# A change to a kernel

A Trainium2 kernel in raw Bass. Each change is traced through the code before it is run; then its result is given, and at the end why.

## The kernel

This version passes the check below. Parts that the changes do not touch are left out, as marked.

~~~python
import itertools
from contextlib import ExitStack
import concourse.bass as bass
from concourse import mybir
F32 = mybir.dt.float32
BF16 = mybir.dt.bfloat16
F32R = mybir.dt.float32r
# ... lines 8 to 13 stand in the diff
AX_X = mybir.AxisListType.X
P = 128
TILES = 8
SLOTS = 4
WIN = 128
CHUNK = 256
# ... lines 20 to 22 left out
DENSE = ((0, 15), (29, 44), (58, 73), (84, 91))
SUPER = 15
SPAN = 12
NARROW = 32
STRIPS = 4
HALVES = TILES // STRIPS
BLOCKS = 7
# ... lines 30 to 35 stand in the diff
    HID = w1.shape[1]
    DH, HT = D // P, HID // P
    HP = HT // 2
    GE = TILES * P
    NG = -(-E // GE)
    TAIL = E - (NG - 1) * GE
    NWIN = -(-N // WIN)
    NCOL = max(N, NWIN * WIN) + WIN
    NB = -(-N // P)
    NCH = N // CHUNK
    REM = N - NCH * CHUNK
    BPC = CHUNK // P
    REMB = N - (NB - 1) * P
    HB = 8
# ... lines 50 to 53 left out
    ND = len(DENSE)
    DG = [g1 - g0 for g0, g1 in DENSE]
    DT = [n * TILES for n in DG]
    NSG = [-(-n // SUPER) for n in DT]
    G0, T0, S0 = ([sum(n[:d]) for d in range(ND + 1)] for n in (DG, DT, NSG))
    NT, NS, MSG = T0[ND], S0[ND], max(NSG)
    STEP = ND * NB
    assert all(g1 < NG for g0, g1 in DENSE) and 4 < NSG[0] and MSG <= 8
    SPARSE = [k for k in range(NG) if not any(g0 <= k < g1 for g0, g1 in DENSE)]
# ... lines 63 to 68 stand in the diff
    LATER = range(1, 4)
    STEPS_AT = {a: [[] for _ in range(NSP)] for a in LATER}
    BETWEEN = {a: [] for a in LATER}
    for a in LATER:
        for d in range(ND):
            g0, b0 = (ENDS[d - 1] + 1, 0) if d else (0, BEGUN[a])
# ... lines 75 to 82 left out
    def retire_plan(added, pairs):
# ... lines 84 to 90 left out
        at, when = [[] for _ in range(last + 1)], 0
# ... lines 92 to 96 left out
    def bounds(added, at):
        when = {c: t for t, cs in enumerate(at) for c in cs}
        least, most = [], []
        for k in range(NG):
            here = min(int((k + 0.5) * GE * N / E) // CHUNK, NCH)
            gone = [c for c in when if when[c] < added[k]]
            least.append(max([CHUNK * (c + 1) for c in gone if c < here], default=0))
# ... lines 104 to 139 stand in the diff
    with ExitStack() as ctx:
        def sb(name, shape, dt=F32):
            return ctx.enter_context(nc.sbuf_tensor(name, shape, dt))
        def sem(name):
            return ctx.enter_context(nc.semaphore(name))
        ps = ctx.enter_context(nc.psum_tensor("ps", [P, 8, 512], F32))
        iota = sb("iota", [P, P])
        iotap = sb("iotap", [P, 1])
        ident = sb("ident", [P, P])
# ... lines 149 to 161 left out
        offs = sb("offs", [1, NT], I32)
        bases = sb("bases", [1, NS], I32)
# ... lines 164 to 169 left out
        acc = sb("acc", [P, DH, NCOL])
        ring = sb("ring", [P, SLOTS, TILES, D])
        hot = sb("hot", [P, 2, TILES, NARROW])
        place = sb("place", [P, 2, HALVES, WIN])
        strips = sb("strips", [P, 2, HALVES * D])
        counts = sb("counts", [P, 2, HALVES], BF16)
# ... lines 176 to 181 stand in the diff
        bnmv = sb("bnmv", [P, HT, 2])
        bntmp = sb("bntmp", [P, 3, HT])
# ... lines 184 to 186 left out
        us = sb("us", [P, 2, DH, CHUNK])
# ... lines 188 to 193 left out
        relx = sb("relx", [P, TILES])
        u_at = [0]
# ... lines 196 to 212 stand in the diff
        rowt = part(vreg, 2 * P + 2 * NT)[0:1, :]
# ... lines 214 to 217 left out
        ownrows = part(vreg, 2 * BPC * D).rearrange("p (u b d) -> p u b d", u=2, b=BPC)
        yt = part(vreg, BPC * D).rearrange("p (b d) -> p b d", b=BPC)
# ... lines 220 to 233 stand in the diff
        spare = hs[0:NG, :, :, :].rearrange("p b m n -> p (b m n)")
        dst_i, src_i = spare[:, 0:GE].bitcast(I32), spare[:, GE:2 * GE].bitcast(I32)
# ... lines 236 to 243 stand in the diff
                for i in range(3)]
        shift_f = vreg[0:NG, 4 * GE:SETUP]
# ... lines 246 to 268 left out
        s_pad = sem("s_pad")
# ... lines 270 to 272 left out
        s_degl = sem("s_degl")
# ... lines 274 to 279 left out
        s_bm = sem("s_bm")
# ... lines 281 to 286 stand in the diff
        s_step = sem("s_step")
        s_dacc = sem("s_dacc")
        aggs = [{
            "rows": [sem(f"s_rows{a}_{q}") for q in range(SLOTS)],
            "hot": sem(f"s_hot{a}"),
            "strip": sem(f"s_strip{a}"),
            "kept": sem(f"s_kept{a}"),
            "sum": sem(f"s_sum{a}"),
            "acc": sem(f"s_acc{a}"),
# ... lines 296 to 315 left out
        gx = {k: sem(f"s_x{k}") for k in ("src", "tab", "oh", "gm", "rows", "hot", "sum", "acc", "go")}
        NCH1 = NCH + 1
        STATS_AT = list(range(NG - 2 - HT, NG - 2))
        WELL = max(sum(AT0[:STATS_AT[0]], [])) + 1
# ... lines 320 to 352 left out
        def wait(eng, s, n):
            if not isinstance(n, int) or n > 0:
                eng.wait_ge(s, n)
# ... lines 356 to 381 left out
        MORDER = [NCH, NCH - 1] + list(range(NCH - 1))
# ... lines 383 to 392 left out
                eng.wait_ge(s["rem"], s["remzero"] + 16)
# ... lines 394 to 400 stand in the diff
            eng.dma_start(t[most:NG - 1, :], e[most * GE:at].rearrange("(g e) -> g e", e=GE)).then_inc(landed, 16)
            eng.dma_start(t[NG - 1:NG, 0:TAIL], e[at:E].rearrange("(a e) -> a e", a=1)).then_inc(landed, 16)
        def load_own(eng, a, s, r, c):
            u = r % 2
            wait(eng, s["tt"], s["zero"] + r - 1)
# ... lines 406 to 438 left out
        def _(sp):
            sp.wait_ge(s_const, 1)
            load_edges(sp, src_i, src, s_edge[0])
            sp.dma_start(w1_s, w1.rearrange("(h p) n -> p h n", p=P)).then_inc(s_wts, 16)
            for l in range(3):
                sp.dma_start(wraw[l], wl[l].rearrange("(h p) n -> p h n", p=P)).then_inc(s_wts, 16)
            for i, v in enumerate((b1, gamma, beta)):
                sp.dma_start(bnrow[i * HT:(i + 1) * HT, :], v.rearrange("(m p) -> m p", p=P)).then_inc(s_wts, 16)
            for i, v in enumerate((b2, *bl)):
                sp.dma_start(bias_bc[:, i, :], v.rearrange("(a n) -> a n", a=1).to_broadcast([P, D])).then_inc(s_wts, 16)
            sp.wait_ge(s_edgef, 1)
# ... lines 450 to 467 stand in the diff
                    if 0 < c < NCH:
                        store_hidden(sp, fast[0], c - 1)
            sp.wait_ge(aggs[0]["acc"], NG)
# ... lines 471 to 478 stand in the diff
                    store_rows(sp, 0, mlps, r - 1, MORDER[r - 1])
            store_rows(sp, 0, mlps, NCH, MORDER[NCH])
            tabled(sp, mlps)
            for a in range(1, 4):
                if a > 1:
                    sp.wait_ge(s_done, a)
# ... lines 485 to 498 left out
        def _(pool):
# ... lines 500 to 508 left out
            for i, row in enumerate((LEAST, MOST)):
                k = 0
                while k < NG:
# ... lines 512 to 514 left out
                    pool.memset(least[:, i, k:e], float(row[k]))
# ... lines 516 to 532 stand in the diff
            for r, c in enumerate(MORDER):
                if r > 1:
                    pool.wait_ge(mlps["relu"], (r - 1) * HT)
# ... lines 536 to 545 left out
        def _(act):
            def roots(a, s, r, n):
                rows, nb = min(n, P), len(blocks(n))
# ... lines 549 to 551 left out
            def scale_rows(a, s, r, c):
# ... lines 553 to 555 left out
                wait(act, s["tb"][u], s["tbzero"][u] + 16 * (r // 2))
# ... lines 557 to 560 left out
            def keep_strips(a, i):
                g = aggs[a]
                wait(act, g["sum"], i - 1)
                if a == 0:
# ... lines 565 to 573 stand in the diff
                wait(act, s["hst"][u], c // 2 * 16)
# ... lines 575 to 578 left out
            def general(a):
# ... lines 580 to 594 left out
                with act.Fori(0, NG) as k:
                    act.wait_ge(gx["gm"], (k + base) * NB + 1)
                    act.dma_start(srcx, src_d[bass.ds(k, 1), :].to_broadcast([P, GE])).then_inc(gx["src"], 16)
                    for m in range(NROW):
                        act.wait_ge(gx["gm"], (k + base) * NB + (m * HB + 1))
                        at = m * HB * P
# ... lines 601 to 605 left out
                for c in range(NCH + 1):
# ... lines 607 to 611 left out
                    else:
# ... lines 613 to 615 left out
                        else:
# ... lines 617 to 622 stand in the diff
                else:
# ... lines 624 to 628 left out
            for l in range(3):
                act.wait_ge(s_wtp, l + 1)
                act.copy(wt_s[:, l, :, :], halves(ps[:, 2 + l, :], D)).then_inc(s_wtc, 1)
# ... lines 632 to 641 stand in the diff
                    keep_hidden(fast[0], c)
# ... lines 643 to 662 left out
            def widen(k):
                n, bl = k // BLOCKS, k % BLOCKS
# ... lines 665 to 671 left out
            def feed(k, stored_by):
                n, bl = k // BLOCKS, k % BLOCKS
# ... lines 674 to 726 left out
        def _(pe):
# ... lines 728 to 742 left out
            for l in range(3):
                for ih in range(DH):
                    for oh in range(DH):
                        at = ih * D + oh * P
# ... lines 747 to 749 left out
            pe.transpose(ps[:, 7, 0:3 * HT], bnrow[:, :], ident[0:3 * HT, 0:3 * HT]).then_inc(s_wtp, 1)
            pe.wait_ge(s_wtc, 4)
            def tile_keys():
# ... lines 753 to 759 stand in the diff
                        for j in range(TILES):
                            at = T0[d] + j * DG[d]
# ... lines 762 to 768 left out
            def sums(bank, rows, hots, signal):
                for h in range(DH):
                    for j in range(TILES):
                        ins = pe.matmul(bank[:, h * WIN:(h + 1) * WIN], rows[:, j, h * P:(h + 1) * P], hots[:, j, :],
                                        start=(j == 0), stop=(j == TILES - 1))
                ins.then_inc(signal, 1)
# ... lines 775 to 792 stand in the diff
            def group_sums(a, i):
# ... lines 794 to 815 stand in the diff
                wait(pe, s["owned"], z + r)
                if a == 0:
                    wait(pe, s["hs"], c * HP)
                for b, rows in blocks(size(c)):
                    for h in range(DH):
                        at = h * CHUNK + b * P
# ... lines 822 to 845 left out
            def general(a):
                s = slow[a]
                def rows_by_source(k, m, n, start, stop):
                    pe.wait_ge(gx["tab"], (k * NROW + (m + 1)) * 16)
                    for b in range(n):
                        pe.wait_ge(gx["oh"], k * NB + (m * HB + b + 1))
                        rows = REMB if stop else P
# ... lines 853 to 860 left out
                    pe.sem_inc(gx["sum"])
                base = a * NG
                with pe.Fori(0, NG) as n:
# ... lines 864 to 871 left out
                    with pe.Fori(0, NWIN) as w:
                        pe.wait_ge(gx["hot"], k * NWIN + w + 1)
                        pe.wait_ge(gx["acc"], k * NWIN + w + 1)
# ... lines 875 to 877 left out
                for c in range(NCH + 1):
                    transpose_own(a, s, c, c)
                    if a == 0:
# ... lines 881 to 890 stand in the diff
                if k == 0:
                    tile_keys()
                if k == 2:
# ... lines 894 to 904 stand in the diff
                u = r % 2
                wait(pe, mlps["v"], (r - 2) * STEPS[0] + 1 if r > 1 else 0)
                for b, rows in blocks(size(c)):
                    for m in range(HT):
                        if b == 0:
                            pe.wait_ge(mlps["relu"], r * HT + m + 1)
# ... lines 911 to 913 left out
            def dense_step(a, d, b):
                k = step_of(a, d, b)
                n, bl = k // BLOCKS, k % BLOCKS
# ... lines 917 to 962 left out
        def _(dve):
# ... lines 964 to 983 left out
            for u in range(HALVES):
                at = 2 + 2 * TILES + u * STRIPS
# ... lines 986 to 1011 left out
            def tile_rows(step):
                dve.wait_ge(s_kt, 1)
                for i, t in enumerate((lot, keyt)):
# ... lines 1015 to 1021 stand in the diff
                        ins = dve.tensor_copy(t[:, T0[d]:T0[d + 1]].rearrange("p (g j) -> p j g", j=TILES),
                                              ps[0:1, 6 + i, T0[d]:T0[d + 1]].rearrange("p (j g) -> p j g", g=DG[d]))
                ins.then_inc(s_kt, 1)
# ... lines 1025 to 1031 stand in the diff
                dve.tensor_tensor(wide, tops, lows, ALU.subtract)
                dve.tensor_tensor(less, lows, tops, ALU.subtract)
# ... lines 1034 to 1042 left out
                step(dve.tensor_reduce(worst[:, 2 * LIMITS:2 * LIMITS + 1], worst[:, LIMITS:2 * LIMITS], AX_X, ALU.max))
                step(dve.tensor_scalar(early[:, :], worst[:, 2 * LIMITS:2 * LIMITS + 1], 0.5, None, ALU.is_lt))
# ... lines 1045 to 1056 stand in the diff
                    skip_runtime_bounds_check_because="the row is cut to these bounds where it is made")
                return starts
            def make_hot(a, i, k):
                g = aggs[a]
                wait(dve, g["sum"], i - 1)
                dve.tensor_tensor(hot[:, i % 2, :, :], rel[:, k, :].unsqueeze(2).to_broadcast([P, TILES, NARROW]),
                                  iota[:, 0:NARROW].unsqueeze(1).to_broadcast([P, TILES, NARROW]), ALU.is_equal)
                dve.tensor_tensor(place[:, i % 2, :, :], shift[:, k, :].unsqueeze(2).to_broadcast([P, HALVES, WIN]),
                                  iota[:, :].unsqueeze(1).to_broadcast([P, HALVES, WIN]), ALU.is_equal).then_inc(g["hot"], 1)
            def add_group(a, i, k):
                g = aggs[a]
# ... lines 1068 to 1095 stand in the diff
                dve.wait_ge(*adds)
                to = acc[:, :, cols(c)]
                dve.tensor_tensor(to, to, halves(ps[:, OWNBANK[0], :], size(c)), ALU.add).then_inc(s["owned"], 1)
# ... lines 1099 to 1106 left out
            def keep_stats():
                for e in range(2):
                    at = stats[:, :, WELL - 1, 3 * e:3 * e + 3]
# ... lines 1110 to 1123 left out
            def rows_done(a, s, r, c):
                K, u, n = STEPS[a], r % 2, size(c)
                rows, bs = min(n, P), blocks(n)
# ... lines 1127 to 1162 left out
                if a == 0:
                    wait(dve, s["tb"][u], s["tbzero"][u] + 16 * (r // 2))
# ... lines 1165 to 1168 left out
            def general(a):
                s, base = slow[a], a * NG
# ... lines 1171 to 1176 stand in the diff
                def at_source(k, b):
                    dve.wait_ge(gx["gm"], k * NB + b + 1)
                    dve.tensor_scalar(ohx, srcx, pcur[:, :], None, ALU.is_equal).then_inc(gx["oh"], 1)
                    dve.wait_ge(gx["oh"], k * NB + b + 1)
                    dve.tensor_scalar(pcur[:, :], pcur[:, :], float(P), None, ALU.add)
                    dve.drain()
                with dve.Fori(0, NG) as n:
                    k = n + base
                    dve.wait_ge(gx["src"], k * 16 + 16)
# ... lines 1186 to 1189 left out
                    dve.wait_ge(gx["gm"], k * NB + (NB + 1))
                    dve.tensor_copy(rows_x, ps[:, :, 0:D]).then_inc(gx["rows"], 1)
                    dve.tensor_copy(relx[:, :], dstt[:, bass.ds(n, 1), :].rearrange("p g t -> p (g t)"))
                    dve.drain()
                    with dve.Fori(0, NWIN) as w:
                        one_hot(hotx, relx[:, :]).then_inc(gx["hot"], 1)
# ... lines 1196 to 1202 stand in the diff
                        hidden_in(s, c, (gx["acc"], (base + NG) * NWIN + 1))
                        for pr in range(HP):
# ... lines 1205 to 1210 left out
                            keep_stats()
                    else:
# ... lines 1213 to 1219 stand in the diff
            dve.wait_ge(s_const, 3)
# ... lines 1221 to 1232 stand in the diff
                    step(dve.drain())
# ... lines 1234 to 1244 left out
                for c in AT0[k]:
                    if c != AT0[k][0]:
                        hidden_in(fast[0], c, (aggs[0]["acc"], k + 1))
                    for pr in range(HP):
                        hidden_out(fast[0], c, pr)
# ... lines 1250 to 1255 stand in the diff
                    begin_stats(STATS_AT.index(k)).then_inc(s_bn, 1)
                if k == NG - 2:
                    dve.wait_ge(s_bn, HT)
# ... lines 1259 to 1264 stand in the diff
                ins = dve.bn_aggr(bnmv[:, m, :], stats[:, m, WELL - 1:NCH1, :].rearrange("p c s -> p (c s)"))
# ... lines 1266 to 1272 left out
            step(dve.tensor_tensor(bntmp[:, 0, :], bnmv[:, :, 0], b1_c, ALU.add))
# ... lines 1274 to 1279 stand in the diff
            step(dve.reciprocal(dinv[:, :], degroot[:, :]))
            dve.wait_ge(s_bst, 16 * NS)
            for r, c in enumerate(MORDER):
                rows_done(0, mlps, r, c)
            for a in range(1, 4):
                s, r, done = fast[a], 0, (a - 1) * NS
                make_hot(a, 0, SPARSE[0])
                for i, k in enumerate(SPARSE):
# ... lines 1288 to 1292 left out
                    if i in ENDS:
# ... lines 1294 to 1298 left out
                        for n, g in enumerate(order_g):
                            if g == 1:
                                dve.wait_ge(s_dacc, done + n)
                            to = acc[:, :, bass.ds(starts[g], P)]
# ... lines 1303 to 1330 left out
~~~

## The check

Each version is built for the chip and then run in the instruction-level simulator with its race detector on. The run must end, and the outputs must be finite and agree with the reference within bounds. A version can fail by a data race, a semaphore race, a deadlock, NaN or inf, wrong values, a read of memory that it has not written, or a refusal by the build. The simulator fills memory that was never written with NaN and refuses most reads of bytes that still belong to an earlier tile. The race detector takes semaphore waits and drains, with what follows from them, as order. Queue order serves between TensorE's matmuls and transposes, except in the row-tile case below; on another engine it does not order a compute instruction's write after an earlier compute instruction's read, whatever the distance. It also counts as data races, when nothing orders them, two engines on one PSUM bank and 32-partition quadrant, reads included; two matmuls from different row tiles of one tiling mode into one bank and quadrant; and two Pool instructions in which different Q7 cores both read or both write the same 16 partitions, the cores being counted from each operand's start partition. A wait on an engine's compute instruction covers its earlier compute instructions. Most reads of SBUF or PSUM bytes last written under another tensor's name are refused, padding included.

## Change 1, to the kernel above

~~~diff
--- before.py
+++ after.py
@@ -8,6 +8,7 @@
 FP16 = mybir.dt.float16
 I32 = mybir.dt.int32
 U8 = mybir.dt.uint8
+U16 = mybir.dt.uint16
 U32 = mybir.dt.uint32
 ALU = mybir.AluOpType
 ACT = mybir.ActivationFunctionType
@@ -30,6 +31,8 @@
 HALVED = 2
 UPPER = -4096
 FRONT = 4
+PARTS = 2
+FAR = 1000
 def gnn_kernel(nc, x, src, dst, w1, b1, gamma, beta, w2, b2, wl, bl, out):
     N, D = x.shape
     E = src.shape[0]
@@ -63,6 +66,26 @@
     NSP = len(SPARSE)
     EVERY = list(range(NG))
     DLOADS = NB // BLOCKS
+    QD = ND - 1
+    QN = NSG[QD]
+    QGROUPS = list(range(*DENSE[QD]))
+    GATH0 = [k for k in range(NG) if k not in QGROUPS]
+    QSTART, QLEN = 14, 16
+    QFIRST = [QSTART + r * (QLEN + 1) for r in range(QN)]
+    counted = [q0 + QLEN // 2 for q0 in QFIRST][:len(QGROUPS) - QN]
+    ORD, UNIT, QSUMS = [], [], []
+    for n, k in enumerate(GATH0):
+        UNIT.append(len(ORD))
+        ORD.append(k)
+        if n - QLEN + 1 in QFIRST:
+            QSUMS.append(len(ORD))
+        if n - QLEN + 1 in QFIRST or n in counted:
+            ORD.append(QGROUPS[len(ORD) - len(UNIT)])
+    assert sorted(ORD) == list(range(NG)) and len(QSUMS) == QN
+    QSTEPS_AT = [[] for _ in range(NG)]
+    for q in range(QN * NB):
+        QSTEPS_AT[UNIT[QFIRST[q // NB] + q % NB * QLEN // NB]].append(q)
+    XSPLIT_AT = {UNIT[3 + b // 2]: list(range(b, min(b + 2, NB))) for b in range(0, NB, 2)}
     ENDS = [9, 23, 37, NSP - 8]
     BEGUN = [0, 7, 14, 14]
     CLOSING = {i: 1 for i in range(NSP - 6, NSP - 1)}
@@ -104,36 +127,44 @@
             most.append(min([CHUNK * c for c in gone if c > here], default=PAD_DST))
             assert here not in gone
         return least, most
-    added0 = EVERY
+    added0 = [ORD.index(k if k not in QGROUPS else QGROUPS[0] - 1) for k in range(NG)]
+    assert QSUMS[-1] <= added0[QGROUPS[0]]
     added1 = [SPARSE.index(k) if k in SPARSE else 1 + ENDS[[g0 <= k < g1 for g0, g1 in DENSE].index(True)]
               for k in range(NG)]
     assert max(added1) == NSP - 1
     AT0, AT1 = retire_plan(added0, NG), retire_plan(added1, NSP - 4)
     bound0, bound1 = bounds(added0, AT0), bounds(added1, AT1)
-    LEAST = [max(a, b) for a, b in zip(bound0[0], bound1[0])]
-    MOST = [min(a, b) for a, b in zip(bound0[1], bound1[1])]
+    MID = [(k + 0.5) * GE * N / E for k in range(NG)]
+    LEAST = [max(a, b, int(m) - FAR) for a, b, m in zip(bound0[0], bound1[0], MID)]
+    MOST = [min(a, b, int(m) + FAR) for a, b, m in zip(bound0[1], bound1[1], MID)]
+    assert (2 * FAR * E / N / GE + 3) * GE < 65536
     ORDER0 = [c for cs in AT0 for c in cs]
     ORDER1 = [c for cs in AT1 for c in cs]
     assert ORDER0 == list(range(NCH + 1)) and sorted(ORDER1) == ORDER0
     EARLY_AT, LATE_AT = [[] for _ in range(NG)], [[] for _ in range(NG)]
-    FIRST, LAST = [], []
-    for d in range(ND):
-        for g in range(NSG[d]):
-            k, e = (2 + n * (NG - 3) // NS for n in (S0[d] + g, S0[d] + g + 1))
-            t0, t1 = T0[d] + g * SUPER, T0[d] + min(DT[d], (g + 1) * SUPER)
-            FIRST.append(t0)
-            LAST.append(t1 - 1)
-            at = t0
-            for here, n in ((LATE_AT[k], 5), (EARLY_AT[k + 1], 3), (LATE_AT[k + 1], 3)) if e - k == 3 else (
-                    (LATE_AT[k], 4), (EARLY_AT[k + 1], 2), (LATE_AT[k + 1], 2), (EARLY_AT[k + 2], 2), (LATE_AT[k + 2], 2)):
-                here += range(at, min(at + n, t1 - 1))
-                at = min(at + n, t1 - 1)
-            EARLY_AT[e - 1] += range(at, t1)
+    BORD = [*range(S0[QD], S0[QD + 1]), *range(S0[QD])]
+    FIRST, LAST, SEQ = [], [], []
+    for n, sg in enumerate(BORD):
+        d = max(d for d in range(ND) if S0[d] <= sg)
+        t0 = T0[d] + (sg - S0[d]) * SUPER
+        tiles = min(DT[d] - (sg - S0[d]) * SUPER, SUPER)
+        k, e = (2 + m * (len(GATH0) - 3) // NS for m in (n, n + 1))
+        at, end = len(SEQ), len(SEQ) + tiles
+        SEQ += range(t0, t0 + tiles)
+        FIRST.append(at)
+        LAST.append(end - 1)
+        for here, m in (((LATE_AT[UNIT[k]], 5), (EARLY_AT[UNIT[k + 1]], 3), (LATE_AT[UNIT[k + 1]], 3)) if e - k == 3 else
+                ((LATE_AT[UNIT[k]], 4), (EARLY_AT[UNIT[k + 1]], 2), (LATE_AT[UNIT[k + 1]], 2),
+                 (EARLY_AT[UNIT[k + 2]], 2), (LATE_AT[UNIT[k + 2]], 2))):
+            here += range(at, min(at + m, end - 1))
+            at = min(at + m, end - 1)
+        EARLY_AT[UNIT[e - 1]] += range(at, end)
     BUILD_AT = [a + b for a, b in zip(EARLY_AT, LATE_AT)]
-    assert sum(BUILD_AT, []) == list(range(NT))
+    assert sum(BUILD_AT, []) == list(range(NT)) == sorted(SEQ)
     x1_d = nc.dram_tensor("x1_d", (N, D), F32).ap()
     tables = [nc.dram_tensor(f"table{i}_d", (N, D), F32).ap() for i in range(2)]
     parts = [nc.dram_tensor(f"parts{i}_d", (NB * P, HALVED * D), F32).ap() for i in range(2)]
+    xparts = nc.dram_tensor("xparts_d", (NB * P, HALVED * D), F32).ap()
     h_d = nc.dram_tensor("h_d", ((NCH + 1) * P, HT * CHUNK), F32).ap()
     ad_d = nc.dram_tensor("ad_d", (ND, P, MSG, NB * P), U8).ap()
     src_d = nc.dram_tensor("src_d", (NG, GE), F32).ap()
@@ -176,6 +207,7 @@
         placeb = sb("placeb", [P, 2, HALVES, WIN], BF16)
         shift = sb("shift", [P, NG, HALVES])
         deg = sb("deg", [NB, P])
+        deg16 = sb("deg16", [NB, P], U16)
         degsum = sb("degsum", [P, NB])
         degroot = sb("degroot", [P, NB])
         dinv = sb("dinv", [P, NB])
@@ -196,17 +228,18 @@
         def part(region, n):
             u_at[0] += n
             return region[:, u_at[0] - n:u_at[0]]
-        NBP = NB + NB % 2
+        NBP = -(-NB // PARTS) * PARTS
         TB = 6
         JW = NBP * SPAN
         SETUP = 4 * GE + HALVES * P
         BUILD = max(SETUP, NBP * P // 4 + TB * (P // 2) + TB * (JW // 2))
-        VCOLS = max(BUILD + P // 2 + JW // 2 + 2 * P + 2 * NT, (2 * HALVED + 7) * BPC * D)
+        VCOLS = max(BUILD + P // 2 + JW // 2 + 2 * P + 2 * NT, (2 * HALVED + 7) * BPC * D, NWIN * WIN)
         vreg = sb("vreg", [P, VCOLS])
         u_at[0] = 0
         ablk = part(vreg, NBP * P // 4).bitcast(U8).rearrange("p (b n) -> p b n", n=P)
         lohot = part(vreg, TB * (P // 2)).bitcast(BF16).rearrange("p (s n) -> p s n", s=TB)
         jhot = part(vreg, TB * (JW // 2)).bitcast(BF16).rearrange("p (s n) -> p s n", s=TB)
+        degx = vreg[0:1, 0:NWIN * WIN]
         u_at[0] = BUILD
         iotal = part(vreg, P // 2).bitcast(FP16)
         iotaj = part(vreg, JW // 2).bitcast(FP16)
@@ -220,14 +253,20 @@
         assert u_at[0] <= VCOLS
         rel_f, lo_f, key_f, hi_f = (vreg[0:NG, i * GE:(i + 1) * GE] for i in range(4))
         mask_f = us[0:NG, :, :, :].rearrange("p s h n -> p (s h n)")
-        DEGC = -(-NCOL // 8) * 8
+        DEGC = -(-NCOL // 2)
         ACOLS = MSG * BLOCKS * P // 4
         BCOLS = BLOCKS * HALVED * D
         KCOLS = DEGC + DH * HID + HT * (NCH + 1) * 6
-        UCOLS = max(KCOLS + 2 * HT * CHUNK, 2 * ACOLS + BCOLS + 2 * MSG * P)
+        UCOLS = max(KCOLS + 2 * HT * CHUNK, 2 * ACOLS + BCOLS)
+        wide = sb("wide", [P, 2, MSG, P], F32R)
+        wflat = wide[:, :, :, :].rearrange("p u s n -> p (u s n)")
+        QROWS = HALVED * D
+        hq = wflat[:, 0:3 * QROWS].rearrange("p (s n) -> p s n", s=3)
+        wideq = wflat[:, 3 * QROWS:3 * QROWS + 2 * P].rearrange("p (u n) -> p u n", u=2)
+        abq = sb("abq", [P, 2, BLOCKS * P], U8)
         u_at[0] = 0
         with nc.sbuf_tensor("ureg", [P, UCOLS], F32) as ureg:
-            degrow = part(ureg, DEGC)
+            degrow = part(ureg, DEGC).bitcast(U16)
             w1_s = part(ureg, DH * HID).rearrange("p (h n) -> p h n", h=DH)
             stats = part(ureg, HT * (NCH + 1) * 6).rearrange("p (m c s) -> p m c s", m=HT, s=6)
             hs = part(ureg, 2 * HT * CHUNK).rearrange("p (u m n) -> p u m n", u=2, m=HT)
@@ -236,8 +275,7 @@
         dst_f, src_f = spare[:, 2 * GE:3 * GE], spare[:, 3 * GE:4 * GE]
         abuf = [sb("abuf0", [P, MSG, BLOCKS * P], U8)]
         hbuf = sb("hbuf", [P, BLOCKS, HALVED * D], F32R)
-        wide = sb("wide", [P, 2, MSG, P], F32R)
-        assert ACOLS + BCOLS + 2 * MSG * P <= KCOLS
+        assert ACOLS + BCOLS <= KCOLS
         abuf.append(sb("abuf1", [P, MSG, BLOCKS * P], U8))
         RAW = 3 * DH * D
         wraw = [acc[:, 1, NCOL - RAW + i * DH * D:NCOL - RAW + (i + 1) * DH * D].rearrange("p (h d) -> p h d", h=DH)
@@ -281,6 +319,15 @@
         s_ba = sem("s_ba")
         s_bz = sem("s_bz")
         s_bst = sem("s_bst")
+        s_xq = [sem(f"s_xq{i}") for i in range(2)]
+        s_xd = sem("s_xd")
+        s_xst = [sem(f"s_xst{i}") for i in range(2)]
+        s_ql = [sem(f"s_ql{i}") for i in range(2)]
+        s_qr = [sem(f"s_qr{i}") for i in range(3)]
+        s_qw = sem("s_qw")
+        s_qstep = sem("s_qstep")
+        s_dega = sem("s_dega")
+        s_degx = sem("s_degx")
         s_ld = [sem(f"s_ld{i}") for i in range(2)]
         s_rl = [sem(f"s_rl{i}") for i in range(2)]
         s_wide = sem("s_wide")
@@ -394,7 +441,16 @@
         SOURCE = (x, tables[0], tables[1], tables[0])
         COUNT = DH * WIN + WIN
         OWNBANK = (1, 0, 0, 0)
-        BUILDBANK = (2, 6)
+        STRIPBANK, SUMBANK, QBANK = (2, 4, 4, 4), (3, 5, 5, 5), 4
+        KEYBANK = (0, 4)
+        FREE = (0, 1)
+        def built(t):
+            return ps[:, 5 + t % 2:7 + t % 2, 0:JW // PARTS]
+        def xrows(b):
+            return REMB if b == NB - 1 else P
+        def xsplit(b):
+            at = b % 2 * HALVED * D
+            return us[:, :, :, :].rearrange("p u h n -> p (u h n)")[:, at:at + HALVED * D]
         def load_edges(eng, t, e, landed):
             most, at = (NG - 1) // 16 * 16, (NG - 1) * GE
             eng.dma_start(t[0:most, :], e[0:most * GE].rearrange("(g e) -> g e", e=GE)).then_inc(landed, 16)
@@ -450,18 +506,24 @@
             sp.dma_start(src_d[:, :], src_f).then_inc(s_srcst, 16)
             def store_block(g):
                 sp.wait_ge(s_ba, LAST[g] + 1)
-                d = max(d for d in range(ND) if S0[d] <= g)
-                sp.dma_start(ad_d[d, :, g - S0[d], :],
+                d = max(d for d in range(ND) if S0[d] <= BORD[g])
+                sp.dma_start(ad_d[d, :, BORD[g] - S0[d], :],
                              ablk[:, 0:NB, :].rearrange("p b n -> p (b n)")).then_inc(s_bst, 16)
             sp.wait_ge(s_key, KEYS)
             load_own(sp, 0, fast[0], 0, 0)
             sp.wait_ge(s_bz, 1)
-            for t in parts:
+            for t in (*parts, xparts):
                 sp.dma_start(t[N:NB * P, :], vreg[0:P - REMB, 0:HALVED * D]).then_inc(s_pad, 16)
-            for k in EVERY:
+            for k in range(NG):
+                for b in XSPLIT_AT.get(k, ()):
+                    wait(sp, s_xst[b % 2], b // 2 * 16)
+                    sp.dma_start(xsplit(b)[0:xrows(b), D:HALVED * D], x[b * P:b * P + xrows(b), :]).then_inc(s_xq[b % 2], 16)
                 for t in BUILD_AT[k]:
                     if t in LAST:
                         store_block(LAST.index(t))
+                for b in XSPLIT_AT.get(k, ()):
+                    sp.wait_ge(s_xd, 2 * b + 2)
+                    sp.dma_start(xparts[b * P:b * P + xrows(b), :], xsplit(b)[0:xrows(b), :]).then_inc(s_xst[b % 2], 16)
                 for c in AT0[k]:
                     if c < NCH:
                         load_own(sp, 0, fast[0], c + 1, c + 1)
@@ -471,8 +533,8 @@
             sp.wait_ge(s_done, 1)
             sp.dma_start(w2_s, w2.rearrange("(m p) n -> p m n", p=P)).then_inc(s_w2, 16)
             full = (NB - 1) * P
-            sp.dma_start(deg[0:NB - 1, :], degrow[0:1, 0:full]).then_inc(s_degl, 16)
-            sp.dma_start(deg[NB - 1:NB, 0:N - full], degrow[0:1, full:N]).then_inc(s_degl, 16)
+            sp.dma_start(deg16[0:NB - 1, :], degrow[0:1, 0:full]).then_inc(s_degl, 16)
+            sp.dma_start(deg16[NB - 1:NB, 0:N - full], degrow[0:1, full:N]).then_inc(s_degl, 16)
             for r, c in enumerate(MORDER):
                 load_residual(sp, x, 0, mlps, r, c)
                 if r > 0:
@@ -516,17 +578,19 @@
                     k = e
             for n, v in enumerate(LIMIT):
                 pool.memset(limits[:, n:n + 1], float(v))
+            pool.memset(deg16[:, :], 0.0)
             pool.memset(deg[:, :], 0.0).then_inc(s_const, 1)
             def gather(a, table, groups):
                 g = aggs[a]
                 for i, k in enumerate(groups):
-                    wait(pool, g["strip"], i + 1 - SLOTS)
+                    if i >= SLOTS:
+                        pool.wait_ge(g["strip"], (i - SLOTS if a else UNIT[i - SLOTS]) + 1)
                     for j in range(TILES):
                         at = bass.IndirectOffsetOnAxis(ap=idx[:, k, j:j + 1].bitcast(U32), axis=0)
                         pool.indirect_dma_start(out=ring[:, i % SLOTS, j, :], out_offset=None, in_=table[0:N, :],
                                                 in_offset=at).then_inc(g["rows"][i % SLOTS], 16)
             pool.wait_ge(s_idx, 2)
-            gather(0, x, EVERY)
+            gather(0, x, GATH0)
             pool.wait_ge(fast[0]["hst"][0], 16 * (NCH // 2))
             pool.wait_ge(fast[0]["hst"][1], 16 * (NCH // 2 - 1))
             pool.wait_ge(s_done, 1)
@@ -565,9 +629,13 @@
                     act.wait_ge(g["hot"], i + 1)
                     act.copy(placeb[:, i % 2, :, :], place[:, i % 2, :, :])
                 act.wait_ge(g["strip"], i + 1)
-                ins = act.copy(strips[:, i % 2, :], ps[:, 4, :])
+                if a > 0 or i in UNIT:
+                    ins = act.copy(strips[:, i % 2, :], ps[:, STRIPBANK[a], :])
+                elif i in QSUMS:
+                    act.wait_ge(s_qstep, (QSUMS.index(i) + 1) * NB)
+                    act.copy(strips[:, i % 2, :], ps[:, QBANK, :])
                 if a == 0:
-                    ins = act.copy(counts[:, i % 2, :], ps[:, 5, COUNT:COUNT + HALVES])
+                    ins = act.copy(counts[:, i % 2, :], ps[:, SUMBANK[0], COUNT:COUNT + HALVES])
                 ins.then_inc(g["kept"], 1)
             def keep_hidden(s, c):
                 u, n = c % 2, size(c)
@@ -617,6 +685,11 @@
                             scale_rows(a, s, c, c)
                         store_rows(act, a, s, c, c)
                 if a == 0:
+                    act.wait_ge(gx["acc"], NG * NWIN + 1)
+                    full = (NB - 1) * P
+                    act.dma_start(deg[0:NB - 1, :], degx[0:1, 0:full]).then_inc(s_degx, 16)
+                    act.dma_start(deg[NB - 1:NB, 0:N - full], degx[0:1, full:N]).then_inc(s_degx, 16)
+                    act.wait_ge(s_degx, 32)
                     act.wait_ge(s["hst"][0], 16 * (NCH // 2))
                     act.wait_ge(s["hst"][1], 16 * (NCH // 2 - 1))
                     act.wait_ge(s["hs"], NCH1 * HP)
@@ -632,10 +705,39 @@
             act.wait_ge(s_wtp, 4)
             act.copy(bncol[:, :], ps[:, 7, 0:3 * HT]).then_inc(s_wtc, 1)
             act.wait_ge(s_srcst, 16)
-            for k in EVERY:
+            def quick_sources(n):
+                r, c = n // DLOADS, n % DLOADS * BLOCKS * P
+                wait(act, s_qw, (n - 1) * BLOCKS)
+                act.wait_ge(s_bst, 16 * (r + 1))
+                act.dma_start(abq[:, n % 2, :], ad_d[QD, :, r, c:c + BLOCKS * P]).then_inc(s_ql[n % 2], 16)
+            def quick_rows(q):
+                b = q % NB
+                wait(act, s_qstep, q - 2)
+                act.wait_ge(s_xst[b % 2], (b // 2 + 1) * 16)
+                act.dma_start(hq[:, q % 3, :].bitcast(F32), xparts[b * P:(b + 1) * P, :]).then_inc(s_qr[q % 3], 16)
+            def quick_widen(q):
+                n, bl = q // BLOCKS, q % BLOCKS
+                if bl == 0:
+                    act.wait_ge(s_ql[n % 2], (n // 2 + 1) * 16)
+                wait(act, s_qstep, q - 1)
+                act.copy(wideq[:, q % 2, :], abq[:, n % 2, bl * P:(bl + 1) * P]).then_inc(s_qw, 1)
+                if bl == BLOCKS - 1 and n + 2 < QN * DLOADS:
+                    quick_sources(n + 2)
+            for k in range(NG):
                 keep_strips(0, k)
                 if k == 0:
                     act.wait_ge(s_kt, 2)
+                if k == UNIT[QSTART - 1]:
+                    for n in range(2):
+                        quick_sources(n)
+                        quick_rows(n)
+                        quick_widen(n)
+                    quick_rows(2)
+                for q in QSTEPS_AT[k]:
+                    if q + 2 < QN * NB:
+                        quick_widen(q + 2)
+                    if q + 3 < QN * NB:
+                        quick_rows(q + 3)
                 if k == 2:
                     flag = regular(act)
                 for c in AT0[k]:
@@ -753,7 +855,7 @@
                 pe.wait_ge(s_key, 6)
                 for i, t in enumerate((lo_f, key_f)):
                     for j in range(TILES):
-                        pe.transpose(ps[:, 2 * i + j // 4, (j % 4) * P:(j % 4) * P + NG],
+                        pe.transpose(ps[:, KEYBANK[i] + j // 4, (j % 4) * P:(j % 4) * P + NG],
                                      t[:, j * P:(j + 1) * P], ident[0:NG, 0:NG])
                 for i in range(2):
                     for d, (g0, g1) in enumerate(DENSE):
@@ -775,18 +877,20 @@
             def group_strips(a, i):
                 g = aggs[a]
                 pe.wait_ge(g["hot"], i + 1)
-                pe.wait_ge(g["rows"][i % SLOTS], (i // SLOTS + 1) * 16 * TILES)
                 wait(pe, g["kept"], i)
-                for u in range(HALVES):
-                    for j in range(STRIPS):
-                        ins = pe.matmul(ps[j * NARROW:(j + 1) * NARROW, 4, u * D:(u + 1) * D],
-                                        hot[:, i % 2, u * STRIPS + j, :], ring[:, i % SLOTS, u * STRIPS + j, :],
-                                        start=True, stop=True, tile_position=(0, j * NARROW))
+                if a > 0 or i in UNIT:
+                    n = i if a else UNIT.index(i)
+                    pe.wait_ge(g["rows"][n % SLOTS], (n // SLOTS + 1) * 16 * TILES)
+                    for u in range(HALVES):
+                        for j in range(STRIPS):
+                            ins = pe.matmul(ps[j * NARROW:(j + 1) * NARROW, STRIPBANK[a], u * D:(u + 1) * D],
+                                            hot[:, i % 2, u * STRIPS + j, :], ring[:, n % SLOTS, u * STRIPS + j, :],
+                                            start=True, stop=True, tile_position=(0, j * NARROW))
                 if a == 0:
                     wait(pe, g["acc"], i)
                     for u in range(HALVES):
                         for j in range(STRIPS):
-                            ins = pe.matmul(ps[j * NARROW:(j + 1) * NARROW, 5, COUNT + u:COUNT + u + 1],
+                            ins = pe.matmul(ps[j * NARROW:(j + 1) * NARROW, SUMBANK[0], COUNT + u:COUNT + u + 1],
                                             hot[:, i % 2, u * STRIPS + j, :], ones[:, :],
                                             start=True, stop=True, tile_position=(0, j * NARROW))
                 ins.then_inc(g["strip"], 1)
@@ -794,22 +898,37 @@
                 g = aggs[a]
                 pe.wait_ge(g["kept"], i + 1)
                 wait(pe, g["acc"], i)
-                for h in range(DH):
+                for h in range(DH) if a > 0 or i in UNIT else ():
                     for u in range(HALVES):
-                        ins = pe.matmul(ps[:, 5, h * WIN:(h + 1) * WIN], strips[:, i % 2, u * D + h * P:u * D + (h + 1) * P],
+                        ins = pe.matmul(ps[:, SUMBANK[a], h * WIN:(h + 1) * WIN],
+                                        strips[:, i % 2, u * D + h * P:u * D + (h + 1) * P],
                                         place[:, i % 2, u, :], start=(u == 0), stop=(u == HALVES - 1))
+                for h in range(DH) if a == 0 and i in QSUMS else ():
+                    for e in range(HALVED):
+                        ins = pe.matmul(ps[:, SUMBANK[0], h * P:(h + 1) * P],
+                                        strips[:, i % 2, e * D + h * P:e * D + (h + 1) * P],
+                                        ident[:, :], start=(e == 0), stop=(e == HALVED - 1))
                 if a == 0:
                     for u in range(HALVES):
-                        ins = pe.matmul(ps[0:1, 5, DH * WIN:DH * WIN + WIN], counts[:, i % 2, u:u + 1],
+                        ins = pe.matmul(ps[0:1, SUMBANK[0], DH * WIN:DH * WIN + WIN], counts[:, i % 2, u:u + 1],
                                         placeb[:, i % 2, u, :], start=(u == 0), stop=(u == HALVES - 1))
                 ins.then_inc(g["sum"], 1)
             def build(t):
                 pe.wait_ge(s_oh, t + 1)
-                wait(pe, s_ba, t - 1)
-                for e in range(2):
-                    ins = pe.matmul(ps[:, BUILDBANK[t % 2] + e, 0:JW // 2], lohot[:, t % TB, :], jhot[:, t % TB, e * JW // 2:(e + 1) * JW // 2],
+                n = JW // PARTS
+                for e in (FREE[t % 2], 1 - FREE[t % 2]):
+                    wait(pe, s_ba, t - 1 if e == FREE[t % 2] else t)
+                    ins = pe.matmul(built(t)[:, e, :], lohot[:, t % TB, :], jhot[:, t % TB, e * n:(e + 1) * n],
                                     start=True, stop=True)
                 ins.then_inc(s_bm, 1)
+            def quick_step(q):
+                r, b = q // NB, q % NB
+                pe.wait_ge(s_qr[q % 3], (q // 3 + 1) * 16)
+                pe.wait_ge(s_qw, q + 1)
+                if b == 0 and r > 0:
+                    pe.wait_ge(aggs[0]["kept"], QSUMS[r - 1] + 1)
+                pe.matmul(ps[:, QBANK, :], wideq[:, q % 2, :], hq[:, q % 3, :],
+                          start=(b == 0), stop=(b == NB - 1)).then_inc(s_qstep, 1)
             def transpose_own(a, s, r, c):
                 u, z = r % 2, s["zero"]
                 pe.wait_ge(s["own"][u], (s["xzero"][u] + r // 2 + 1) * 16)
@@ -881,10 +1000,12 @@
                         hidden(s, c)
                     else:
                         layer(a, s, c, c)
-            for k in EVERY:
+            for k in range(NG):
                 group_strips(0, k)
                 for t in EARLY_AT[k]:
                     build(t)
+                for q in QSTEPS_AT[k][:1]:
+                    quick_step(q)
                 for c in AT0[k]:
                     transpose_own(0, fast[0], c, c)
                 group_sums(0, k)
@@ -894,11 +1015,13 @@
                     flag = regular(pe)
                 for t in LATE_AT[k]:
                     build(t)
+                for q in QSTEPS_AT[k][1:]:
+                    quick_step(q)
                 for c in AT0[k]:
                     hidden(fast[0], c)
             with pe.If(flag < 1):
                 general(0)
-            pe.wait_ge(s_degl, 32)
+            pe.wait_ge(s_dega, 1)
             pe.transpose(ps[:, 6, 0:NB], deg[:, :], ident[0:NB, 0:NB]).then_inc(s_degt, 1)
             pe.wait_ge(s_w2, 16)
             for r, c in enumerate(MORDER):
@@ -1015,7 +1138,7 @@
                     for e in range(2):
                         for d, (g0, g1) in enumerate(DENSE):
                             dve.tensor_copy(t[:, G0[d]:G0[d + 1], 4 * e:4 * e + 4].rearrange("p g t -> p t g"),
-                                            ps[:, 2 * i + e, :].rearrange("p (t g) -> p t g", g=P)[:, :, g0:g1])
+                                            ps[:, KEYBANK[i] + e, :].rearrange("p (t g) -> p t g", g=P)[:, :, g0:g1])
                 lows, tops = rowt[:, 2 * P:2 * P + NT], rowt[:, 2 * P + NT:2 * P + 2 * NT]
                 for i, t in enumerate((lows, tops)):
                     for d in range(ND):
@@ -1025,7 +1148,7 @@
                 dve.wait_ge(s_kt, 2)
                 off, wide, less, past = (vreg[0:1, n * NT:(n + 1) * NT] for n in range(4))
                 span, under, over = (vreg[0:1, 4 * NT + n * NG:4 * NT + (n + 1) * NG] for n in range(3))
-                for g, (t0, t1) in enumerate(zip(FIRST, LAST)):
+                for g, t0, t1 in zip(BORD, (SEQ[t] for t in FIRST), (SEQ[t] for t in LAST)):
                     dve.tensor_scalar(bases[:, g:g + 1], lows[:, t0:t0 + 1], 0.0, float(N - 1), ALU.max, ALU.min)
                     dve.tensor_tensor(off[:, t0:t1 + 1], lows[:, t0:t1 + 1],
                                       lows[:, t0:t0 + 1].to_broadcast([1, t1 + 1 - t0]), ALU.subtract)
@@ -1045,12 +1168,12 @@
             def one_hot(out, at):
                 return dve.tensor_tensor(out, at.unsqueeze(2).to_broadcast([P, TILES, WIN]),
                                          iota[:, :].unsqueeze(1).to_broadcast([P, TILES, WIN]), ALU.is_equal)
-            def add(a, start, bank):
-                if a == 0:
-                    to = degrow[0:1, bass.ds(start, WIN)]
-                    dve.tensor_tensor(to, to, bank[0:1, DH * WIN:DH * WIN + WIN], ALU.add)
+            def add(start, bank):
                 to = acc[:, :, bass.ds(start, WIN)]
                 return dve.tensor_tensor(to, to, bank[:, 0:DH * WIN].rearrange("p (h n) -> p h n", h=DH), ALU.add)
+            def add_count(row, start, bank):
+                to = row[0:1, bass.ds(start, WIN)]
+                return dve.tensor_tensor(to, to, bank[0:1, DH * WIN:DH * WIN + WIN], ALU.add)
             def columns(row, at, n, most):
                 _, starts = nc.values_load_multi_w_load_instructions(
                     row[0:1, at:at + n], [mybir.EngineType.DVE], min_val=0, max_val=most,
@@ -1068,28 +1191,41 @@
                 start, = columns(ctl, k, 1, N - 1)
                 wait(dve, g["acc"], i)
                 dve.wait_ge(g["sum"], i + 1)
-                add(a, start, ps[:, 5, :]).then_inc(g["acc"], 1)
+                if a == 0:
+                    ins = add_count(degrow, start, ps[:, SUMBANK[0], :])
+                    if i in QSUMS:
+                        start, = columns(bases, S0[QD] + QSUMS.index(i), 1, N - 1)
+                if a > 0 or i in UNIT or i in QSUMS:
+                    ins = add(start, ps[:, SUMBANK[a], :])
+                ins.then_inc(g["acc"], 1)
+            def split_x(b):
+                dve.wait_ge(s_xq[b % 2], (b // 2 + 1) * 16)
+                t = xsplit(b)[0:xrows(b), :]
+                dve.tensor_scalar(t[:, 0:D].bitcast(I32), t[:, D:HALVED * D].bitcast(I32), UPPER, None,
+                                  ALU.bitwise_and).then_inc(s_xd, 1)
+                dve.wait_ge(s_xd, 2 * b + 1)
+                dve.tensor_tensor(t[:, D:HALVED * D], t[:, D:HALVED * D], t[:, 0:D], ALU.subtract).then_inc(s_xd, 1)
             def tile_hot(t):
-                at, j = t // TILES, t % TILES
+                at, j = SEQ[t] // TILES, SEQ[t] % TILES
                 wait(dve, s_bm, t - TB + 1)
                 dve.tensor_scalar(lohot[:, t % TB, :], iotal, lot[:, at, j:j + 1], None, ALU.is_equal)
                 dve.tensor_scalar(jhot[:, t % TB, :], iotaj, keyt[:, at, j:j + 1], None, ALU.is_equal).then_inc(s_oh, 1)
             def clear_block(g):
                 wait(dve, s_bst, g * 16)
                 if g == 1:
-                    dve.wait_ge(s_pad, 32)
+                    dve.wait_ge(s_pad, 48)
                 dve.memset(ablk[:, :, :], 0.0).then_inc(s_bz, 1)
                 dve.wait_ge(s_bz, g + 1)
             def add_tile(t):
                 if t in FIRST:
                     clear_block(FIRST.index(t))
-                off, = columns(offs, t, 1, P - SPAN)
+                off, = columns(offs, SEQ[t], 1, P - SPAN)
                 dve.wait_ge(s_bm, t + 1)
                 wait(dve, s_ba, t)
                 if t == 0:
-                    dve.wait_ge(s_pad, 32)
-                to = ablk[:, :, bass.ds(off, SPAN)].rearrange("p (e b) n -> p e b n", e=2)
-                tile = ps[:, BUILDBANK[t % 2]:BUILDBANK[t % 2] + 2, 0:JW // 2].rearrange("p e (b n) -> p e b n", n=SPAN)
+                    dve.wait_ge(s_pad, 48)
+                to = ablk[:, :, bass.ds(off, SPAN)].rearrange("p (e b) n -> p e b n", e=PARTS)
+                tile = built(t).rearrange("p e (b n) -> p e b n", n=SPAN)
                 dve.tensor_tensor(to, to, tile, ALU.add).then_inc(s_ba, 1)
             def hidden_in(s, c, adds):
                 dve.wait_ge(s["tt"], s["zero"] + c + 1)
@@ -1171,6 +1307,8 @@
                 if a == 0:
                     dve.sem_inc(gx["acc"])
                     dve.memset(degrow[0:1, :], 0.0)
+                    dve.wait_ge(s_bst, 16 * NS)
+                    dve.memset(degx, 0.0)
                 dve.memset(acc[:, :, :], 0.0)
                 dve.drain()
                 dve.sem_inc(gx["go"])
@@ -1196,7 +1334,9 @@
                         dve.wait_ge(gx["hot"], k * NWIN + w + 1)
                         dve.tensor_scalar(relx[:, :], relx[:, :], -float(WIN), None, ALU.add)
                         dve.wait_ge(gx["sum"], k * NWIN + w + 2)
-                        add(a, w * WIN, ps[:, 7, :]).then_inc(gx["acc"], 1)
+                        if a == 0:
+                            add_count(degx, w * WIN, ps[:, 7, :])
+                        add(w * WIN, ps[:, 7, :]).then_inc(gx["acc"], 1)
                         dve.wait_ge(gx["acc"], k * NWIN + w + 2)
                 for c in range(NCH + 1):
                     if a == 0:
@@ -1213,7 +1353,7 @@
                         take(a, s, c, c, ())
                         rows_done(a, s, c, c)
             dve.wait_ge(s_idx, 8)
-            make_hot(0, 0, 0)
+            make_hot(0, 0, ORD[0])
             dve.memset(acc[:, 0, :], 0.0)
             dve.memset(degrow[0:1, :], 0.0)
             dve.memset(acc[:, 1, 0:NCOL - RAW], 0.0)
@@ -1221,12 +1361,12 @@
             dve.wait_ge(s_wtp, 3)
             dve.memset(acc[:, 1, NCOL - RAW:NCOL], 0.0)
             dve.drain()
-            for k in EVERY:
+            for k in range(NG):
                 if k + 1 < NG:
-                    make_hot(0, k + 1, k + 1)
+                    make_hot(0, k + 1, ORD[k + 1])
                 for t in EARLY_AT[k]:
                     add_tile(t)
-                add_group(0, k, k)
+                add_group(0, k, ORD[k])
                 if k == 0:
                     step = order(dve, s_key)
                     step(dve.drain())
@@ -1250,6 +1390,8 @@
                         next_hot()
                 for t in ahead:
                     tile_hot(t)
+                for b in XSPLIT_AT.get(k, ()):
+                    split_x(b)
                 if k == 2:
                     flag = regular(dve)
                 if k in STATS_AT:
@@ -1259,6 +1401,7 @@
                     keep_stats().then_inc(s_bn, 1)
             with dve.If(flag < 1):
                 general(0)
+                dve.wait_ge(s_degx, 32)
             dve.wait_ge(s_bn, HT + 1)
             dve.drain()
             for m in range(HT):
@@ -1274,6 +1417,8 @@
             step(dve.tensor_tensor(bntmp[:, 2, :], b1_c, bntmp[:, 0, :], ALU.subtract))
             step(dve.tensor_tensor(bntmp[:, 1, :], bntmp[:, 2, :], bnscale[:, :], ALU.mult))
             step(dve.tensor_tensor(bnbias[:, :], bntmp[:, 1, :], beta_c, ALU.add))
+            dve.wait_ge(s_degl, 32)
+            dve.tensor_tensor(deg[:, :], deg[:, :], deg16[:, :], ALU.add).then_inc(s_dega, 1)
             dve.wait_ge(s_degt, 1)
             step(dve.tensor_scalar(degsum[:, :], ps[:, 6, 0:NB], 1.0, None, ALU.add))
             dve.wait_ge(s_rt, 2)
~~~

### Trace

1. Hunks in order.
- `U16`, `PARTS = 2`, `FAR = 1000`: constants.
- Plan lists `GATH0`, `ORD`, `UNIT`, `QSUMS`, `QSTEPS_AT`, `XSPLIT_AT`: the last dense range leaves the gather of pass 0.
- `added0`, `LEAST`/`MOST`, `BORD`, `SEQ`: block order, bounds, new asserts.
- New DRAM `xparts`; SBUF `deg16`, `degx` (in `vreg`), `wide` moved ahead of `ureg`, views `hq` and `wideq`, `abq`; `degrow` becomes U16.
- Nine new semaphores.
- Banks for pass 0: strip 2, sum 3, `QBANK` 4, keys (0, 4), `built` 5 to 7.
- SP: pad of `xparts`, `xsplit` loads and stores in `us`, degree DMAs into `deg16`.
- Pool: `deg16` memset, strip wait through `UNIT`.
- ACT: `keep_strips` branches, `degx` DMAs, `quick_*`.
- PE: `group_strips`, `group_sums`, `build`, `quick_step`, wait on `s_dega`.
- DVE: `add_count`, `split_x`, `s_pad` 48, `deg += deg16`.

2. Do the plan asserts hold? `DT = [120,120,120,56]`, `NSG = [8,8,8,4]`, `NS = 28`, `QN = 4`, seven `QGROUPS`. `QFIRST = [14,31,48,65]`, `counted = [22,39,56]`. Insertions follow n = 22, 29, 39, 46, 56, 63, 80, seven in all, provided `GATH0` has 81 entries; `g1 < NG` gives NG ≥ 92, so at least 85. `QSUMS = [31,50,69,87]`. `added0[84]` is the index of group 83, which is 83 + 7 = 90, and 87 ≤ 90 holds. N and E are not printed, so the `FAR` assert cannot be evaluated.

3. Build banks. Even t uses banks 5, 6; odd t uses 6, 7; bank 6 is shared. t=1: order e = (1, 0). Bank 7 waits `s_ba ≥ 0` (skipped), bank 6 waits `s_ba ≥ 1`, the add of tile 0. t=2: bank 5 waits `s_ba ≥ 1` (tile 0 was its last reader), bank 6 waits `s_ba ≥ 2` (tile 1 read). The matmul that overlaps `add_tile(t-1)` is thus always in the bank that add does not touch. The banks of `hidden` and the writes in `transpose_own` are left out.

4. `KEYBANK (0, 4)`: keys occupy banks 0, 1, 4, 5, with rows in 6, 7. At k=0 the strips use 2 and 3, clear of these. Builds start at `UNIT[2]`, behind `s_oh`, which DVE raises after `tile_rows`, so bank 5 is read before it is rebuilt. Bank 4 is first written by `quick_step(0)` at `UNIT[14]`, after PE has waited on many later DVE `hot` increments.

5. Banks 2 and 3 earlier hold transposed weights (`ps[:, 2 + l, :]`). `pe.wait_ge(s_wtc, 4)` precedes the loop and closes that reuse.

6. Gather ring. Gather i ≥ 4 waits `strip ≥ UNIT[i-4] + 1`; `strip` rises once per `ORD` position, and position `UNIT[i-4]` is the reader of slot i % 4. PE uses `n = UNIT.index(i)` for both slot and count, matching the producer.

7. Inserted positions, i = 31. In `group_strips` PE runs only the count matmuls, so `ins` is defined. ACT waits `sum ≥ 30` for the strips slot, then `s_qstep ≥ NB`, then copies bank 4. Round 0's steps sit at `UNIT[14..29]` = positions up to 30, issued earlier on PE. Round 1 starts at `UNIT[31] = 33` with `kept ≥ 32`, which covers ACT's read of bank 4. For i = 23 (counted only) DVE does `add_count` alone and increments `acc`. Bank 3 alternates PE counts (`acc ≥ i`), ACT read (`strip`), PE sums (`kept`), DVE read (`sum`), each ordered.

8. Quick pipeline. `quick_widen(q)` waits `s_qstep ≥ q-1` for slot q % 2; `quick_rows(q)` waits `s_qstep ≥ q-2` for slot q % 3, last read by step q-3. `quick_sources(n)` waits `s_qw ≥ (n-1)*7`, the widens of load n-2. Its `s_bst ≥ 16(r+1)`: block g+1's store needs `clear_block(g+1)`, which waits `s_bst ≥ 16(g+1)`, so the stores never overlap and the count is unambiguous. `BORD` builds the four quick blocks first, around units 2 to 14. Deadlock? In ACT's turn k, `quick_widen(q+2)` needs step q; PE issues the first step before `group_sums(k)` and the rest after it, needing only `kept ≥ k+1`, already raised. With three steps a, a+1, a+2 in a turn, step a+2 needs `s_qw ≥ a+3`, from the widen ACT issues for q = a, which waits on step a (and on `s_ql` when `bl == 0`). No cycle forms.

9. The prologue loop: n=0 does sources 0, rows 0, widen 0. n=1 does sources 1, rows 1, `quick_widen(1)`, whose n is 1 // 7 = 0, reading load 0 already waited for. Consistent.

10. `quick_rows` writes `hq...bitcast(F32)` from an F32 source on the ACT queue. The Trainium skill, "DMA: Bandwidth & Descriptors", makes a float32r destination a cast, allowed on GpSimd only; the bitcast keeps this a plain copy. Rows N to NB·P of `xparts` come from the pad DMA: is it ordered before ACT's read? DVE waits `s_pad ≥ 48` in `add_tile(0)`, and ACT waits on later DVE increments, so it is.

11. `xsplit` in `us`. The load of b waits `s_xst[b%2] ≥ (b//2)*16`, the store of b-2; `split_x` waits on `s_xq`; the store waits `s_xd ≥ 2b+2`. `s_xd` has one producer in order. `mask_f` also lies in `us`; SP waits `s_key ≥ KEYS` first, and its readers are left out. `quick_rows` waits on `s_xst` while a later store on that semaphore might fly: store b+2 follows load b+2, issued only after store b completed, so a count of `(b//2+1)*16` always includes b.

12. `add_count` into U16 `degrow`. Output is SBUF, the inputs one SBUF and one PSUM, small integers exact in fp32. Successive adds wait `acc ≥ i`, and that increment covers the earlier instruction. `degrow` spans 2·DEGC ≥ NCOL elements. The DMA to `deg16` is U16 to U16. The Pool memset of `deg16` precedes the `s_const` increment that DVE waits on (`s_const ≥ 3`), and SP waits `acc ≥ NG` before the `deg16` DMAs.

13. `deg += deg16`. Fast path: `deg` is zero and `deg16` the counts. Slow path: `degrow` is zeroed, `deg` comes from `degx`, and DVE waits `s_degx ≥ 32`. `s_degl` needs SP's `s_done ≥ 1`, whose increment is left out; if it came after this new DVE wait the kernel would hang, and the printed lines do not show that. PE reaches the `deg` transpose through `s_dega`.

14. Space. `wide` (8 KiB) now lies outside `ureg` and `abq` adds 1792 B, while `DEGC` halves. `VCOLS` may grow to `NWIN * WIN`. The total cannot be formed without N. `hq` and `wideq` take 3·2D + 256 columns; bank-wide `ps[:, QBANK, :]` implies 2D = 512, giving 1792 ≤ 2048. Later `widen` writes into `wide` come after PE's `s_qstep = 4·NB`, which ACT waits on at i = 87.

15. Weighing. No printed line yields a certain fault. The open risks are bank use by the unprinted `hidden` against banks 4 to 7, the SBUF total, and the exactness of the split float32r sum. The riskiest new access is the PE write into shared bank 6, closed by `wait(pe, s_ba, t - 1 if e == FREE[t % 2] else t)`. The forecast is a pass.

Verdict before the run: it passes the check (chance of passing: 62 in 100).

### Result

The version passed the check. It also gave the right result on a Trainium2 chip.

## Why change 1 passed

A near version read memory that it had not written, or went out of bounds:

~~~text
RuntimeError: Attempt to read data for sbuf tensor deg16 (id: 37) accessed memory that's partially uninitialized
~~~

From that version to this one:

~~~diff
--- before.py
+++ after.py
@@ -579,4 +579,5 @@
             for n, v in enumerate(LIMIT):
                 pool.memset(limits[:, n:n + 1], float(v))
+            pool.memset(deg16[:, :], 0.0)
             pool.memset(deg[:, :], 0.0).then_inc(s_const, 1)
             def gather(a, table, groups):
~~~

The most fragile place is the new tile `deg16`, shape `[NB, P]`. Its two DMAs fill `deg16[0:NB - 1, :]` and, in the last row, only `deg16[NB - 1:NB, 0:N - full]`. Columns `N - full` to P of that row get no DMA write, yet `dve.tensor_tensor(deg[:, :], deg[:, :], deg16[:, :], ALU.add)` reads the whole tile. The line `pool.memset(deg16[:, :], 0.0)` writes that tail. It stands just before the `deg` memset that increments `s_const`, so a wait on that increment covers it too.

The near version lacks only this memset. Its message says a read of `deg16` met memory that is "partially uninitialized": DMA-filled bytes plus the unwritten tail. The message names no instruction; the add is the only printed reader of `deg16`, so it is likely the one. The rule comes from the check and the message: in most reads every byte an operand covers must have been written under that tensor's name, padding included. In the original kernel the same two DMAs went into `deg`, read whole by the transpose; `pool.memset(deg[:, :], 0.0)` protected that tail.

The tail entries stand for nodes N and above. Whether leftovers there would harm a chip run: not run.

The trace in hindsight. No step found the `deg16` tail: step 12 checked the memset's order, never what it covers, and step 15 ranked bank 6 riskiest. Steps 3, 7, 8 and 11 carried the forecast and recount correctly, except that step 8's "needing only `kept ≥ k+1`" omits waits such as the one on `acc` in `group_sums`, those on `s_oh` and `s_ba` in the builds and those in `transpose_own`, all issued by PE ahead of the later steps.

Step 1, "Nine new semaphores": nine names, fourteen semaphores (2+1+2+2+3+1+1+1+1). Step 4, "Bank 4 is first written by `quick_step(0)`": it earlier holds `ps[:, 2 + l, :]` for l = 2 and the `KEYBANK[1]` keys.

Left-out lines or guesses: step 12 (which `s_const` increment meets DVE's wait), step 4 (`s_oh` after `tile_rows`), step 8 ("units 2 to 14" needs NG), step 13 (`s_done`). The run settles the `FAR` assert, space, `hidden`'s banks, `s_done` and accuracy for these inputs.

To carry over. When a change adds a tile that DMAs fill only up to a ragged edge such as `0:N - full` while an instruction reads it as `[:, :]`, compare the written range with the read range. Then find the memset of that tile, under its own name, that covers the difference and is ordered before the read.
